# Softmax denominator: chunk sums lengthened from four to eight, with part of the adding moved from VectorE to GpSimd

A Trainium2 kernel in raw Bass, reviewed for correctness before it was run.

## The reference

~~~python
import numpy as np
import jax
import jax.numpy as jnp
def _softmax(x, axis=-1):
    return jax.nn.softmax(x, axis=axis)
def _gelu(x):
    return jax.nn.gelu(x, approximate=True)
def _silu(x):
    return jax.nn.silu(x)
def _sigmoid(x):
    return jax.nn.sigmoid(x)
def _layernorm(x, axis=-1, eps=1e-05):
    m = jnp.mean(x, axis=axis, keepdims=True)
    v = jnp.var(x, axis=axis, keepdims=True)
    return (x - m) / jnp.sqrt(v + eps)
def _scatter_add(tgt, idx, src, axis=0):
    return tgt.at[idx].add(src)
def _segment_sum(src, seg, n):
    return jax.ops.segment_sum(src, seg, n)
kernel_name = 'mk_seq_preln_d1_jaxref_r4_3aadac'
def setup_inputs(seed: int=0):
    np.random.seed(seed)
    _w = jnp.asarray
    def _L0_attn_setup():
        import jax, jax.numpy as jnp
        import numpy as np
        B, S, D = (4, 256, 512)
        H, G = (16, 2)
        HD = D // H
        def rotate_half(x):
            x1, x2 = (x[..., :x.shape[-1] // 2], x[..., x.shape[-1] // 2:])
            return jnp.concatenate([-x2, x1], axis=-1)
        key = jax.random.key(seed)
        ks = jax.random.split(key, 9)
        scale = 0.02
        return {'x': jax.random.normal(ks[0], (B, S, D), jnp.float32), 'wq': jax.random.normal(ks[1], (D, D), jnp.float32) * scale, 'bq': jnp.zeros((D,), jnp.float32), 'wk': jax.random.normal(ks[2], (D, G * HD), jnp.float32) * scale, 'bk': jnp.zeros((G * HD,), jnp.float32), 'wv': jax.random.normal(ks[3], (D, G * HD), jnp.float32) * scale, 'bv': jnp.zeros((G * HD,), jnp.float32), 'wo': jax.random.normal(ks[4], (D, D), jnp.float32) * scale, 'bo': jnp.zeros((D,), jnp.float32)}
    _L0_attn_in = _L0_attn_setup()
    def _L0_ffn_setup():
        import jax, jax.numpy as jnp
        import numpy as np
        E4M3_MAX = 448.0
        def _quant_e4m3(t):
            amax = jnp.max(jnp.abs(t)).astype(jnp.float32)
            scale = jnp.maximum(amax / E4M3_MAX, 1e-12)
            fp8 = (t.astype(jnp.float32) / scale).astype(jnp.float8_e4m3fn)
            return (fp8, scale)
        def _scaled_mm(a_fp8, b_fp8, sa, sb):
            acc = jnp.matmul(a_fp8.astype(jnp.float32), b_fp8.astype(jnp.float32))
            return (acc * (sa * sb)).astype(jnp.bfloat16)
        key = jax.random.key(seed)
        k1, k2 = jax.random.split(key)
        x = jax.random.normal(k1, (4, 512, 512), dtype=jnp.bfloat16)
        weight = (jax.random.normal(k2, (512, 512), dtype=jnp.bfloat16) * 0.02).astype(jnp.bfloat16)
        return {'x': x, 'weight': weight}
    _L0_ffn_in = _L0_ffn_setup()
    _d = {'L0_attn_x': _L0_attn_in['x'], 'L0_attn_wq': _L0_attn_in['wq'], 'L0_attn_bq': _L0_attn_in['bq'], 'L0_attn_wk': _L0_attn_in['wk'], 'L0_attn_bk': _L0_attn_in['bk'], 'L0_attn_wv': _L0_attn_in['wv'], 'L0_attn_bv': _L0_attn_in['bv'], 'L0_attn_wo': _L0_attn_in['wo'], 'L0_attn_bo': _L0_attn_in['bo'], 'L0_ffn_weight': _L0_ffn_in['weight']}
    _x0 = _d['L0_attn_x']
    _d['L0_attn_x'] = jax.random.normal(jax.random.fold_in(jax.random.key(seed), 1), (2, 2048, 512), dtype=_x0.dtype)
    del _x0
    return _d
def reference(L0_attn_x, L0_attn_wq, L0_attn_bq, L0_attn_wk, L0_attn_bk, L0_attn_wv, L0_attn_bv, L0_attn_wo, L0_attn_bo, L0_ffn_weight):
    def _L0_attn_ref(x, wq, bq, wk, bk, wv, bv, wo, bo):
        import jax, jax.numpy as jnp
        import numpy as np
        B, S, D = (4, 256, 512)
        H, G = (16, 2)
        HD = D // H
        def rotate_half(x):
            x1, x2 = (x[..., :x.shape[-1] // 2], x[..., x.shape[-1] // 2:])
            return jnp.concatenate([-x2, x1], axis=-1)
        b, s, d = x.shape
        hd = HD
        q = (x @ wq + bq).reshape(b, s, H, hd)
        k = (x @ wk + bk).reshape(b, s, G, hd)
        v = (x @ wv + bv).reshape(b, s, G, hd)
        inv_freq = 1.0 / 2500 ** (jnp.arange(0, hd, 2, dtype=jnp.float32) / hd)
        t = jnp.arange(s, dtype=jnp.float32)
        freqs = jnp.outer(t, inv_freq)
        freqs = jnp.concatenate([freqs, freqs], -1)
        sin = jnp.sin(freqs)[:, None, :]
        cos = jnp.cos(freqs)[:, None, :]
        q = q * cos + rotate_half(q) * sin
        q = q * hd ** (-0.5)
        k = k * cos + rotate_half(k) * sin
        reps = H // G
        k_exp = jnp.repeat(k, reps, axis=2)
        v_exp = jnp.repeat(v, reps, axis=2)
        scores = jnp.einsum('bqhd,bkhd->bhqk', q, k_exp) * hd ** (-0.5)
        attn = jax.nn.softmax(scores, axis=-1)
        out = jnp.einsum('bhqk,bkhd->bqhd', attn, v_exp).reshape(b, s, d)
        return out @ wo + bo
    def _L0_ffn_ref(x, weight):
        import jax, jax.numpy as jnp
        import numpy as np
        E4M3_MAX = 448.0
        def _quant_e4m3(t):
            amax = jnp.max(jnp.abs(t)).astype(jnp.float32)
            scale = jnp.maximum(amax / E4M3_MAX, 1e-12)
            fp8 = (t.astype(jnp.float32) / scale).astype(jnp.float8_e4m3fn)
            return (fp8, scale)
        def _scaled_mm(a_fp8, b_fp8, sa, sb):
            acc = jnp.matmul(a_fp8.astype(jnp.float32), b_fp8.astype(jnp.float32))
            return (acc * (sa * sb)).astype(jnp.bfloat16)
        w_fp8, w_scale = _quant_e4m3(weight)
        x2d = x.reshape(-1, x.shape[-1])
        x_fp8, x_scale = _quant_e4m3(x2d)
        out2d = _scaled_mm(x_fp8, w_fp8.T, x_scale, w_scale)
        return out2d.reshape(*x.shape[:-1], out2d.shape[-1])
    x = L0_attn_x
    x = x + _L0_attn_ref(_layernorm(x, axis=-1), L0_attn_wq, L0_attn_bq, L0_attn_wk, L0_attn_bk, L0_attn_wv, L0_attn_bv, L0_attn_wo, L0_attn_bo)
    x = x + _L0_ffn_ref(_layernorm(x, axis=-1), L0_ffn_weight)
    return x
_drawn_inputs = setup_inputs
def setup_inputs(seed=0):
    import zlib
    import numpy as np
    out = dict(_drawn_inputs(seed))
    spreads = {'L0_attn_bq': (0.0, 0.8),
     'L0_attn_bk': (0.0, 0.8),
     'L0_attn_bv': (0.0, 0.1),
     'L0_attn_bo': (0.0, 0.1)}
    factors = {'L0_attn_wq': 8.0, 'L0_attn_wk': 8.0, 'L0_attn_wv': 8.0}
    for name, (base, spread) in spreads.items():
        noise = np.random.default_rng([zlib.crc32(name.encode()), seed]).standard_normal(out[name].shape)
        drawn = base * np.exp(spread * noise) if base else spread * noise
        out[name] = jnp.asarray(drawn.astype(out[name].dtype))
    for name, factor in factors.items():
        out[name] = (out[name] * factor).astype(out[name].dtype)
    return out
~~~

## The kernel before

This version passed the check below.

Parts that the change does not touch are left out, as marked.

~~~python
from contextlib import ExitStack, contextmanager
import numpy as np
import concourse.bass as bass
from concourse import mybir
F32 = mybir.dt.float32
F32R = mybir.dt.float32r
BF16 = mybir.dt.bfloat16
U32 = mybir.dt.uint32
ALU = mybir.AluOpType
ACT = mybir.ActivationFunctionType
AX = mybir.AxisListType
ds = bass.ds
P = 128
EPS = 1e-5
E4M3_MAX = 448.0
class Steps:
    def __init__(self, eng, sem):
        self.eng, self.sem, self.base, self.k = eng, sem, 0, 0
    def did(self, ins):
        ins.then_inc(self.sem, 1)
        self.k += 1
    def settle(self, k=None):
        self.eng.wait_ge(self.sem, self.base + (self.k if k is None else k))
    @contextmanager
    def loop(self, count, per):
        base, k = self.base, self.k
        with self.eng.Fori(0, count) as i:
            self.base, self.k = base + k + i * per, 0
            yield i
            assert self.k == per, (self.k, per)
        self.base, self.k = base, k + count * per
def layer(nc, x, wq, bq, wk, bk, wv, bv, wo, bo, w_ffn, rope_cos, rope_sin, out):
    B, S, D = x.shape
    HD = rope_cos.shape[1]
    H, G = wq.shape[1] // HD, wk.shape[1] // HD
    KC = D // P
    NT = S // P
    T_ALL = B * NT
    QB = 512
    NQ = S // QB
    TQ = QB // P
    HG = H // G
    QUAD = P // HD
    NQUAD = HG // QUAD
    NC = S // P
    SUM = 4
    KVW = 2 * G * HD
    QKW = D + G * HD
    NR = QKW // HD
    SHIFT_ROW = 3 * HD
    SCALE = 1.0 / HD
    M_LIMIT = 40.0
    assert KC == 4 and QUAD == 4 and NQUAD == 2 and D == 512 and G == 2
    x_t = x.rearrange("b (t p) d -> p (b t) d", p=P)
    out_t = out.rearrange("b (t p) d -> (b t) p d", p=P)
    with ExitStack() as ctx:
        def sb(name, shape, dt):
            return ctx.enter_context(nc.sbuf_tensor(name, shape, dt))
        def psum(name, shape, dt):
            return ctx.enter_context(nc.psum_tensor(name, shape, dt))
        def sem(name):
            return ctx.enter_context(nc.semaphore(name))
# ... lines 63 to 93 left out
        RING = 4
        expo = work[:, 0:8192].rearrange("p (s n) -> p s n", s=2 * RING)
        w_in_place = w_in[:].rearrange("p k n -> p (k n)")
        sums = [work[:, 8192:10240], w_in_place[:, 0:4 * QB]]
        recip = w_in_place[:, 4 * QB:5 * QB]
        tops = work[:, 0:2048]
# ... lines 100 to 146 left out
        k_copied = sem("k_copied")
        waited = sem("waited")
        k_made = sem("k_made")
        xn_ready = sem("xn_ready")
# ... lines 151 to 161 left out
        q_hi = sem("q_hi")
        q_first_parted = sem("q_first_parted")
        q_parted = sem("q_parted")
        q_turned = sem("q_turned")
        q_stored = sem("q_stored")
        pre_scores = sem("pre_scores")
        pre_maxed = sem("pre_maxed")
        pre_turned = sem("pre_turned")
        neg_ready = sem("neg_ready")
        rows_ready = sem("rows_ready")
        shift_stored = sem("shift_stored")
        scores_ready = sem("scores_ready")
        exp_done = sem("exp_done")
        pv_done = sem("pv_done")
        adds_done = sem("adds_done")
        sums_used = sem("sums_used")
        acc_ready = sem("acc_ready")
        acc_copied = sem("acc_copied")
        recip_done = sem("recip_done")
        att_stored = sem("att_stored")
        att_copied = sem("att_copied")
        att_projected = sem("att_projected")
        res_added = sem("res_added")
        y_amax = sem("y_amax")
        y_amax_all = sem("y_amax_all")
        scale_ready = sem("scale_ready")
        y_normed = sem("y_normed")
        y_ready = sem("y_ready")
        y_turned = sem("y_turned")
        yt_stored = sem("yt_stored")
        ffn_done = sem("ffn_done")
        ffn_scaled = sem("ffn_scaled")
        final_ready = sem("final_ready")
        stats_done = sem("stats_done")
        stats2_done = sem("stats2_done")
        out_stored = [sem(f"out_stored{u}") for u in range(4)]
        block = ctx.enter_context(nc.Block())
        QUADS = NQ * NQUAD
        BQ = G * QUADS
        BODY = 8
        def exp_no(n, c, s):
            return n * (2 * NC) + (2 * c + s + 1)
        ADDS = 2 * (SUM - 1)
        def adds_no(n, c, s):
            return n * (NC // SUM * ADDS) + (c // SUM * ADDS + 2 * (max(c % SUM, 1) - 1) + s + 1)
        def built(n, b):
            return (n + b) * TQ + (TQ + 1)
        KEYS_AFTER = list(range(3, NT, 2))
        QUERIES_AFTER = [8, 10, 12, 14]
        PART_AFTER = [5, 7, 9, 11]
        EXP_AHEAD = 4
        AHEAD = 3
        COUNT_AT = [6, 10, 14]
        TURN_AT = [3, 6, 9, 12]
        ITEMS = []
        for c in range(NC):
            ITEMS += [(c, 0), (c, 1)] + ([(TURN_AT.index(c),)] if c in TURN_AT else [])
        assert len(ITEMS) % len(S_ps) == 0
        def slot(*item):
            return S_ps[ITEMS.index(item) % len(S_ps)]
        def wait_for_slot(eng, n, b, *item):
            before = ITEMS.index(item) - len(S_ps)
            m = n if before >= 0 else n - 1
            last = ITEMS[before]
            if len(last) == 2:
                eng.wait_ge(exp_done, m * (2 * NC) + (2 * last[0] + last[1] + 1 + EXP_AHEAD))
            else:
                eng.wait_ge(q_stored, (m + b + 1) * TQ + (last[0] + 2))
        def flat(a):
            return a.rearrange("p a n -> p (a n)")
        @block.sync
        def _(sp):
# ... lines 234 to 271 left out
        def _(pool):
# ... lines 273 to 277 left out
            step.did(pool.affine_select(out=ident[:], in_=ident[:], compare_op=ALU.not_equal, fill=1.0,
                                        base=0, pattern=[[-1, P]], channel_multiplier=1))
            step.settle()
            pool.tensor_copy(ident_bf[:], ident[:]).then_inc(consts_made, 1)
            def part(n, b, tt, start):
                u = tt % 2
                qs = q_split[:, u].rearrange("p h (s r n) -> p h s r n", s=2, r=2)
                q_new = q_rot[:, ds(start, QUAD * HD)].rearrange("p (h n) -> p h n", h=QUAD)[:, :, None, :]\
                    .broadcast_to([P, QUAD, 2, HD])
                pool.wait_ge(q_turned, (n + b + 1) * TQ + tt + 1)
                pool.sem_inc(waited, 1)
                pool.tensor_copy(qs[:, :, 0].bitcast(F32R), q_new).then_inc(q_hi, 1)
                pool.wait_ge(q_hi, n * TQ + tt + 1)
                pool.sem_inc(waited, 1)
                pool.tensor_tensor(qs[:, :, 1], q_new, qs[:, :, 0], ALU.subtract).then_inc(q_parted, 1)
            def build(n, b, f, quad):
                for tt in range(TQ):
                    part(n, b, tt, (f * TQ + tt) * (HG * HD) + quad * (QUAD * HD))
            def powers(first, n, k, parts):
                pool.wait_ge(var_ready, k + 1)
                pool.tensor_tensor(mom[:, 2, ds(first, n)], mom[:, 1, ds(first, n)], half[:, 0:n], ALU.pow)\
                    .then_inc(rstd_ready, 1)
                pool.wait_ge(rstd_ready, k + 1)
                pool.tensor_tensor(mom[:, 7, ds(first, n)], mom[:, 0, ds(first, n)],
                                   mom[:, 2, ds(first, n)], ALU.mult).then_inc(norm_ready, parts)
            for c in range(4):
                powers(c * (NT // 4), NT // 4, c, 1)
            pool.wait_ge(w_landed, 16 * 6)
            with pool.Fori(0, B) as b:
                with pool.Fori(0, NT // 2) as tp:
                    for u in range(2):
                        t = tp * 2 + u
                        T = b * NT + t
                        pool.wait_ge(xn_ready, T + 1)
                        tile = xs[:, ds(T, 1), :].rearrange("p a d -> p (a d)")
                        pool.tensor_tensor(tile, tile, b_out[:], ALU.add).then_inc(bias_added, 1)
                        pool.wait_ge(qk_ready, T + 1)
                        pool.wait_ge(tile_rotated, T + 1)
# ... lines 316 to 319 left out
                pool.wait_ge(norms_ready, b + 1)
                pool.sem_inc(waited, 1)
                pool.partition_all_reduce(bound[:, 2:4], bound[:, 0:2], P, bass.bass_isa.ReduceOp.max)\
                    .then_inc(norms_all, 1)
                pool.wait_ge(norms_all, b + 1)
                pool.tensor_tensor(bound[:, 4:6], bound[:, 2:4], plus_half[:], ALU.pow).then_inc(root_ready, 1)
                powers((b * NT + NT) % T_ALL, NT, b + 4, 4)
                with pool.Fori(0, G * NQ) as f:
                    for i in range(NQUAD):
                        n = b * BQ + f * NQUAD + i
                        pool.wait_ge(att_stored, n + 1)
                        build(n, b, f if i == 0 else (f + 1) % (G * NQ), 1 - i)
            pool.wait_ge(w_amax, 1)
            pool.partition_all_reduce(sc[:, 1:2], sc[:, 0:1], P, bass.bass_isa.ReduceOp.max)\
                .then_inc(w_amax_all, 1)
            pool.wait_ge(var_ready, B + 5)
            pool.tensor_tensor(mom[:, 2, :], mom[:, 1, :], half[:], ALU.pow).then_inc(rstd_ready, 1)
            pool.wait_ge(y_amax, 1)
            pool.partition_all_reduce(sc[:, 9:10], sc[:, 8:9], P, bass.bass_isa.ReduceOp.max)\
                .then_inc(y_amax_all, 1)
            with pool.Fori(0, T_ALL // 4) as t4:
                for u in range(4):
                    T = t4 * 4 + u
                    pool.wait_ge(ffn_scaled, T + 5)
                    pool.wait_ge(out_stored[u], t4 * 16 + 16)
                    pool.tensor_tensor(final[:, u], xs[:, ds(T, 1), :].rearrange("p a d -> p (a d)"),
                                       ffn_bf[:, u], ALU.add).then_inc(final_ready, 1)
        @block.vector
        def _(dve):
            step = Steps(dve, dve_step)
            def quantise(us):
# ... lines 351 to 354 left out
                for u in us:
                    step.did(dve.tensor_scalar(y_pow[:, u % 2], y_pow[:, u % 2], 2.0 ** -6, 1.5 * 2.0 ** 20,
                                               ALU.max, ALU.mult))
                step.settle()
                for u in us:
                    step.did(dve.tensor_tensor(y_sum[:, u % 2], y[:, u], y_pow[:, u % 2], ALU.add))
                step.settle()
                return [dve.tensor_tensor(y_q[:, u], y_sum[:, u % 2], y_pow[:, u % 2], ALU.subtract) for u in us]
            def scales(col):
                step.did(dve.tensor_scalar(sc[:, col + 1:col + 2], sc[:, col:col + 1], 1.0 / E4M3_MAX, 1e-12,
                                           ALU.mult, ALU.max))
                step.settle()
                step.did(dve.reciprocal(sc[:, col + 2:col + 3], sc[:, col + 1:col + 2]))
                step.settle()
            def moments(first, n):
                st = lambda k: stats[:, ds(first, n), k:k + 1].rearrange("p t a -> p (t a)")
                m = lambda k: mom[:, k, ds(first, n)]
                step.did(dve.tensor_tensor(m(0), st(1), st(4), ALU.add))
                step.did(dve.tensor_tensor(m(3), st(1), st(4), ALU.subtract))
                step.did(dve.tensor_tensor(m(4), st(2), st(5), ALU.add))
                step.settle()
                step.did(dve.tensor_scalar(m(0), m(0), -0.5, None, ALU.mult))
                step.did(dve.tensor_tensor(m(5), m(3), m(3), ALU.mult))
                step.did(dve.tensor_scalar(m(4), m(4), 1.0 / D, EPS, ALU.mult, ALU.add))
                step.settle()
                return dve.scalar_tensor_tensor(out=m(1), in0=m(5), scalar=0.25, in1=m(4),
                                                op0=ALU.mult, op1=ALU.add)
            for k, (signal, n) in enumerate([
                    (proj_read, 2), (projected, 2), (att_stored, 2), (res_added, 2), (xn_turned, 2),
                    (xnt_stored, 2), (tile_rotated, 2), (q_turned, 2), (q_stored, 1), (exp_done, EXP_AHEAD),
                    (pv_done, RING), (adds_done, ADDS), (acc_ready, 1), (acc_copied, 1), (recip_done, 1), (sums_used, 1), (y_turned, 4), (y_ready, 4),
                    (yt_stored, 4), (ffn_done, 4), (ffn_scaled, 4), (final_ready, 4), (out_stored[0], 16),
                    (out_stored[1], 16), (out_stored[2], 16), (out_stored[3], 16),
                    (k_stored, 1), (att_projected, 2)]):
                dve.memset(spare[:, k:k + 1], 0.0).then_inc(signal, n)
            step.did(dve.memset(ones[:], 1.0))
            step.did(dve.memset(neg_max[:], 0.0))
            step.did(dve.memset(one_row[:], 0.0))
            step.settle()
            step.did(dve.memset(one_row[SHIFT_ROW:SHIFT_ROW + 1, :], 1.0))
            def attention(b, general):
                def find_maxima(p, through):
                    for c in range(NC):
                        for s in range(2):
                            dve.wait_ge(pre_scores, exp_no(p, c, s))
                            top = tops[:, s * 1024:s * 1024 + 1024]
                            if c == 0:
                                dve.wait_ge(adds_done, ADDS + through * (NC // SUM * ADDS))
                                dve.tensor_copy(top, S_ps[s][:]).then_inc(pre_maxed, 1)
                            else:
                                dve.wait_ge(pre_maxed, exp_no(p, c - 1, s))
                                dve.tensor_tensor(top, S_ps[s][:], top, ALU.max).then_inc(pre_maxed, 1)
                    dve.wait_ge(pre_turned, p + 1)
                    for s in range(2):
                        dve.tensor_reduce(neg_max[:, SHIFT_ROW + 8 * s:SHIFT_ROW + 8 * s + 8],
                                          S_ps[s][:].rearrange("p (e n) -> p e n", e=8), AX.X, ALU.max,
                                          negate=True).then_inc(neg_ready, 1)
                def copy_out(n, place):
                    dve.wait_ge(q_parted, (n + 1) * TQ)
                    dve.wait_ge(pv_done, (n + 1) * NC + RING)
                    dve.tensor_copy(place, acc_ps[:]).then_inc(acc_copied, 1)
                def normalise(n, place):
                    dve.wait_ge(acc_ready, n + 2)
                    dve.reciprocal(recip, den_ps[:]).then_inc(recip_done, 1)
                    dve.wait_ge(recip_done, n + 2)
                    dve.wait_ge(acc_copied, n + 2)
                    dve.tensor_tensor(place, place, recip, ALU.mult).then_inc(att_stored, 1)
                with dve.Fori(0, G) as g:
                    gg = b * G + g
                    if general:
                        find_maxima(gg * (QUADS + 1), gg * QUADS)
                    with dve.Fori(0, NQ) as qb:
                        for i in range(NQUAD):
                            n = gg * QUADS + qb * NQUAD + i
                            place = lambda k: q_rot[:, ds(((g * NQ + qb) * NQUAD + k) * QB, QB)]
                            for c in range(NC):
                                if c % SUM == 0:
                                    continue
                                for s in range(2):
                                    e = c // SUM
                                    add = sums[e % 2][:, s * 1024:s * 1024 + 1024]
                                    dve.wait_ge(exp_done, exp_no(n, c, s) + EXP_AHEAD)
                                    if c % SUM == 1:
                                        if e == 1:
                                            dve.wait_ge(acc_ready, n + 1)
                                        else:
                                            dve.wait_ge(sums_used, n * (NC // SUM - 1) + max(e - 1, 0) + 1)
                                        a = expo[:, (2 * (c - 1) + s) % (2 * RING)]
                                    else:
                                        dve.wait_ge(adds_done, ADDS + adds_no(n, c - 1, s))
                                        a = add
                                    dve.tensor_tensor(add, a, expo[:, (2 * c + s) % (2 * RING)], ALU.add)\
                                        .then_inc(adds_done, 1)
                                if i == 1 and c == 1:
                                    normalise(n - 1, place(0))
                            if general:
                                find_maxima(n + gg + 1, n + 1)
                            copy_out(n, place(i))
                            if i == 1:
                                normalise(n, place(1))
            BATCH = 6 + 1 + 7 * NT + 5 + TQ
            def twice(a, h):
                return a[:, :, None, :].broadcast_to([P, h, 2, HD])
            heads = lambda a: a.rearrange("p (h n) -> p h n", n=HD)
            def take_stats(T):
# ... lines 460 to 468 left out
            with step.loop(B, BATCH) as b:
                step.did(dve.memset(norm2_max[:], 0.0))
                step.settle()
                dve.sem_inc(waited, 1)
                def add_bias(tt, t, T):
                    u = tt % 2
                    dve.wait_ge(projected, T + 3)
                    dve.tensor_tensor(qk_raw[:, u], proj_ps[u][:, 0:QKW], b_in[:, 0:QKW], ALU.add)\
                        .then_inc(qk_ready, 1)
                    dve.tensor_tensor(v_all[:, t, :],
                                      proj_ps[u][:, QKW:D + KVW], b_in[:, QKW:D + KVW], ALU.add)\
                        .then_inc(proj_read, 1)
                def rotate(tt, t, T):
# ... lines 482 to 491 left out
                    dve.wait_ge(squared, T + 1)
                    step.did(dve.tensor_reduce(norm2[:, 0:NR], heads(squares[:, u]), AX.X, ALU.add))
                    lengths = step.k
                    dve.wait_ge(cos_done, T + 1)
                    step.settle(sines)
                    k_new = rot_sin[:, D:QKW]
                    step.did(dve.tensor_tensor(k_new, rot_cos[:, u, D:QKW], rot_sin[:, D:QKW], ALU.add))
                    keys = step.k
                    step.settle(lengths)
                    step.did(dve.tensor_tensor(norm2_max[:], norm2_max[:], norm2[:, 0:NR], ALU.max))
                    step.did(dve.tensor_tensor(
                        q_rot[:].rearrange("p (g t n) -> p g t n", g=G, t=NT)[:, :, t:t + 1, :]
# ... lines 504 to 515 left out
                def part_first(tt):
                    qs = q_split[:, tt % 2].rearrange("p h (s r n) -> p h s r n", s=2, r=2)
                    q_new = twice(heads(q_rot[:, tt * (HG * HD):tt * (HG * HD) + QUAD * HD]), QUAD)
                    dve.wait_ge(q_turned, (b * (BQ + 1)) * TQ + tt + 1)
                    step.did(dve.tensor_copy(qs[:, :, 0].bitcast(F32R), q_new))
                    step.settle()
# ... lines 522 to 532 left out
                step.settle()
                dve.tensor_reduce(bound[:, 1:2], norm2_max[:, H:NR], AX.X, ALU.max).then_inc(norms_ready, 1)
                dve.wait_ge(stats_done, (b + 2) * NT)
                dve.sem_inc(waited, 1)
                moments((b * NT + NT) % T_ALL, NT).then_inc(var_ready, 1)
                dve.wait_ge(root_ready, b + 1)
# ... lines 539 to 547 left out
                dve.wait_ge(bound_ready, b + 1)
                dve.sem_inc(waited, 1)
                general = dve.value_load(small[0:1, 0:1], min_val=0, max_val=1) < 1
                with dve.If(general):
# ... lines 552 to 556 left out
                with dve.Fori(0, NT // 2) as tp:
                    for u in range(2):
                        T = b * NT + tp * 2 + u
                        tile = lambda: xs[:, ds(T, 1), :].rearrange("p a d -> p (a d)")
                        dve.wait_ge(att_projected, T + 3)
                        dve.wait_ge(bias_added, T + 1)
                        dve.tensor_tensor(tile(), X_ps[u][:], tile(), ALU.add).then_inc(res_added, 1)
                        dve.wait_ge(res_added, T + 3)
                        dve.bn_stats(stats[:, ds(T, 1), :].rearrange("p a k -> p (a k)"), tile()).then_inc(stats2_done, 1)
                        dve.tensor_reduce(amax[:, 0, ds(T, 1)], tile(), AX.X, ALU.max).then_inc(stats2_done, 1)
                        dve.tensor_reduce(amax[:, 1, ds(T, 1)], tile(), AX.X, ALU.min).then_inc(stats2_done, 1)
            dve.wait_ge(w_ffn_landed, 16)
# ... lines 569 to 590 left out
            step.settle()
            dve.tensor_reduce(sc[:, 8:9], amax[:].rearrange("p k t -> p (k t)"), AX.X, ALU.max,
                              apply_absolute_value=True).then_inc(y_amax, 1)
            quantise_weight(2)
# ... lines 595 to 601 left out
            with step.loop(T_ALL // 4, 4 * 3) as t4:
                for u in (0, 2):
                    T = t4 * 4 + u
                    dve.wait_ge(y_normed, T + 2)
                    dve.wait_ge(y_turned, T + 2)
                    for ins in quantise((u, u + 1)):
                        ins.then_inc(y_ready, 1)
                    dve.wait_ge(y_ready, T + 6)
        @block.scalar
        def _(act):
# ... lines 612 to 617 left out
            def attention(b, general):
# ... lines 619 to 624 left out
                with act.Fori(0, G) as g:
                    gg = b * G + g
                    act.wait_ge(acc_ready, gg * QUADS + 1)
                    act.activation(k_stack[:, 0, :], flat(k_stack[:, ds(g, 1), :]).bitcast(F32),
                                   ACT.Copy).then_inc(k_copied, 1)
                    if general:
                        act.wait_ge(k_copied, gg + 1)
                        act.activation(k_stack[SHIFT_ROW:P, 0, :],
                                       one_row[SHIFT_ROW:P, :].broadcast_to([P - SHIFT_ROW, S]),
                                       ACT.Copy).then_inc(k_made, 1)
                    act.wait_ge(proj_read, (b + 1) * NT + 2)
                    act.activation(v_cur[:], v_all[:, :, ds(g * HD, HD)], ACT.Copy).then_inc(kv_current, 1)
                    if general:
                        store_shift(gg * (QUADS + 1), 0)
                    with act.Fori(0, NQ) as qb:
                        for i in range(NQUAD):
                            n = gg * QUADS + qb * NQUAD + i
                            for c in range(NC):
                                act.wait_ge(pv_done, n * NC + c + 1)
                                for s in range(2):
                                    act.wait_ge(adds_done, adds_no(n, c, s))
                                    act.wait_ge(scores_ready, gg * AHEAD + exp_no(n, c, s))
                                    act.activation(expo[:, (2 * c + s) % (2 * RING)], slot(c, s)[:], ACT.Exp,
                                                   bias=shift[:], scale=SCALE).then_inc(exp_done, 1)
                                if c in TURN_AT:
                                    tt = TURN_AT.index(c)
                                    store_queries(slot(tt), (n + b + 1) * TQ + tt, tt, 1 - i)
                            if general:
                                store_shift(n + gg + 1, 1 - i)
            with act.Fori(0, B) as b:
                def normed(tt, T):
                    u = tt % 2
                    act.wait_ge(xn_turned, T + 1)
                    act.activation(xn[:, u], xs[:, ds(T, 1), :].rearrange("p a d -> p (a d)"), ACT.Identity,
                                   bias=mom[:, 7, ds(T, 1)], scale=mom[:, 2, ds(T, 1)]).then_inc(xn_ready, 1)
                def store_turned(tt, T):
# ... lines 661 to 677 left out
                for tt in range(NT + 3):
# ... lines 679 to 684 left out
                    if 2 <= tt <= NT + 1:
                        square(*at(tt - 2))
                        if tt - 2 in KEYS_AFTER:
                            store_keys(KEYS_AFTER.index(tt - 2))
                        if tt - 2 in QUERIES_AFTER:
                            k = QUERIES_AFTER.index(tt - 2)
                            store_queries(den_ps, b * (BQ + 1) * TQ + k, k, 0)
                store_keys(NT // 2 - 1)
                act.wait_ge(k_stored, (b + 1) * (NT // 2) + 1)
                act.wait_ge(bound_ready, b + 1)
                act.sem_inc(waited, 1)
                general = act.value_load(small[0:1, 0:1], min_val=0, max_val=1) < 1
                with act.If(general):
                    attention(b, True)
                with act.Else():
                    attention(b, False)
                    act.sem_inc(k_made, G)
                    act.sem_inc(shift_stored, G * (QUADS + 1) * 2)
                act.wait_ge(att_stored, (b + 1) * BQ + 2)
                with act.Fori(0, NQ) as qb:
                    for tt in range(TQ):
                        T = b * NT + qb * TQ + tt
# ... lines 707 to 718 left out
            def normed2(u, T, t):
                act.wait_ge(y_ready, T + 1)
                act.activation(y[:, u], xs[:, ds(t, 1), :].rearrange("p a d -> p (a d)"), ACT.Identity,
                               bias=mom[:, 5, ds(t, 1)], scale=mom[:, 6, ds(t, 1)]).then_inc(y_normed, 1)
            for u in range(4):
                normed2(u, u, u)
            with act.Fori(0, T_ALL // BODY) as tb:
                def store_y(tt):
                    T, u = tb * BODY + tt, tt % 4
                    act.wait_ge(y_turned, T + 5)
                    act.wait_ge(ffn_done, T + 1)
                    act.activation(y_t[:, u].rearrange("p k n -> p (k n)"), yt_ps[u].bitcast(BF16)[:, 0:D],
# ... lines 731 to 741 left out
        def _(pe):
            def attention(b, general):
                def scores_of(bank, s, i, c, rows):
                    for j in range(2):
                        mm = pe.matmul(bank[:, j * QB:(j + 1) * QB], k_stack[0:rows, 0, c * P:(c + 1) * P],
                                       q_stack[0:rows, i, 2 * s + j, :], start=True, stop=True)
                    return mm
                def find_maxima(p, i):
                    for c in range(NC):
                        for s in range(2):
                            if c:
                                pe.wait_ge(pre_maxed, exp_no(p, c - 1, s))
                            scores_of(S_ps[s], s, i, c, SHIFT_ROW).then_inc(pre_scores, 1)
                    pe.wait_ge(pre_maxed, exp_no(p, NC - 1, 1))
                    for e in range(16):
                        mm = pe.transpose(S_ps[e // 8][:, e % 8 * P:(e % 8 + 1) * P],
# ... lines 758 to 763 left out
                    mm.then_inc(rows_ready, 1)
                    pe.wait_ge(shift_stored, p * 2 + 2)
                def score(n, i, c, s):
                    wait_for_slot(pe, n, b, c, s)
                    scores_of(slot(c, s), s, i, c, P).then_inc(scores_ready, 1)
                def weigh(n, c):
                    pe.wait_ge(exp_done, exp_no(n, c, 1) + EXP_AHEAD)
                    if c == 0:
                        pe.wait_ge(acc_copied, n + 1)
                    for j in range(QUAD):
                        mm = pe.matmul(acc_ps[j * HD:(j + 1) * HD, :], v_cur[:, c, :],
                                       expo[:, (2 * c + j // 2) % (2 * RING), j % 2 * QB:(j % 2 + 1) * QB],
                                       start=(c == 0), stop=(c == NC - 1), tile_position=(0, j * HD))
                    mm.then_inc(pv_done, 1)
                def count(n, e):
                    pe.wait_ge(adds_done, ADDS + adds_no(n, e * SUM + SUM - 1, 1))
                    if e == 0:
                        pe.wait_ge(recip_done, n + 1)
                    for j in range(QUAD):
                        mm = pe.matmul(den_ps[j * HD:(j + 1) * HD, :], ones[:],
                                       sums[e % 2][:, j * QB:(j + 1) * QB],
                                       start=(e == 0), stop=(e == NC // SUM - 1), tile_position=(0, j * HD))
                    mm.then_inc(acc_ready if e == NC // SUM - 1 else sums_used, 1)
                with pe.Fori(0, G) as g:
                    gg = b * G + g
                    first = gg * QUADS
                    pe.wait_ge(q_stored, built(first, b))
                    pe.wait_ge(k_copied, gg + 1)
                    pe.wait_ge(kv_current, gg + 1)
                    if general:
                        pe.wait_ge(exp_done, first * (2 * NC) + EXP_AHEAD)
                        pe.sem_inc(waited, 1)
                        pe.wait_ge(k_made, gg + 1)
                        find_maxima(gg * (QUADS + 1), 0)
                    for k in range(AHEAD):
                        score(first, 0, k // 2, k % 2)
                    with pe.Fori(0, NQ) as qb:
                        for i in range(NQUAD):
                            n = first + qb * NQUAD + i
                            score(n, i, 1, 1)
                            if i == 1:
                                count(n - 1, NC // SUM - 1)
                            for c in range(NC):
                                if c == NC - 2:
                                    pe.wait_ge(q_stored, built(n + 1, b))
                                    if general:
                                        pe.wait_ge(exp_done, (n + 1) * (2 * NC) + EXP_AHEAD)
                                        pe.sem_inc(waited, 1)
                                        find_maxima(n + gg + 1, 1 - i)
                                ahead = (n, i, c + 2) if c + 2 < NC else (n + 1, 1 - i, c + 2 - NC)
                                score(*ahead, 0)
                                weigh(n, c)
                                if c < NC - 1:
                                    score(*ahead, 1)
                                if c in COUNT_AT:
                                    count(n, COUNT_AT.index(c))
                                if c + 2 in TURN_AT:
                                    tt = TURN_AT.index(c + 2)
                                    pe.wait_ge(q_parted, n * TQ + tt + 1)
                                    wait_for_slot(pe, n, b, tt)
                                    turn_queries(slot(tt), tt)
                            if i == 1:
                                count(n, NC // SUM - 1)
            def turn_queries(bank, tt):
                for h in range(QUAD):
# ... lines 829 to 831 left out
            with pe.Fori(0, B) as b:
# ... lines 833 to 850 left out
                pe.wait_ge(w_in_landed, (b + 1) * 48)
                pe.sem_inc(waited, 1)
                def turn_keys(j):
                    pe.wait_ge(tile_rotated, b * NT + 2 * j + 4)
                    pe.sem_inc(waited, 1)
                    pe.wait_ge(k_stored, b * (NT // 2) + j + 1)
                    for t in range(2):
# ... lines 858 to 863 left out
                for tt in range(NT):
# ... lines 865 to 869 left out
                    if tt in QUERIES_AFTER:
                        k = QUERIES_AFTER.index(tt)
                        pe.wait_ge(q_first_parted, b * TQ + k + 1)
                        pe.wait_ge(q_stored, b * (BQ + 1) * TQ + k + 1)
                        turn_queries(den_ps, k)
                turn_keys(NT // 2 - 1)
                pe.wait_ge(bound_ready, b + 1)
                pe.sem_inc(waited, 1)
                general = pe.value_load(small[0:1, 0:1], min_val=0, max_val=1) < 1
                with pe.If(general):
# ... lines 880 to 886 left out
                with pe.Fori(0, NT // 2) as tp:
                    for u in range(2):
                        T = b * NT + tp * 2 + u
# ... lines 890 to 904 left out
            with pe.Fori(0, T_ALL // BODY) as tb:
                def turn_y(tt):
                    T, u = tb * BODY + tt, tt % 4
                    pe.wait_ge(y_ready, T + 5)
                    pe.wait_ge(yt_stored, T + 1)
                    for k in range(KC):
                        mm = pe.transpose(yt_ps[u].bitcast(BF16)[:, k * P:(k + 1) * P],
                                          y_q[:, u, k * P:(k + 1) * P], ident_bf[:])
                    mm.then_inc(y_turned, 1)
                def multiply(tt):
                    T, u = tb * BODY + tt, tt % 4
# ... lines 916 to 926 left out
def kernel(**inputs):
# ... lines 928 to 938 left out
    args = [nc.dram_tensor(n, a.shape, mybir.dt.from_np(a.dtype), kind="ExternalInput").ap()
            for n, a in arrays.items()]
    shape = arrays["L0_attn_x"].shape
    result = nc.dram_tensor("result", shape, F32, kind="ExternalOutput").ap()
# ... lines 943 to 946 left out
~~~

## The change

The denominators of the softmax are built by adding exponential tiles chunk by chunk and then summing over partitions with a matmul against ones. The change lengthens each running sum from four chunks to eight, which halves the counting matmuls. It also hands two of every fourteen adds to GpSimd, interleaved with the query splitting that engine already does. A shared helper, `wait_added`, maps each add to the semaphore of the engine that performs it.

~~~diff
--- before.py
+++ after.py
@@ -42,9 +42,10 @@
     HG = H // G
     QUAD = P // HD
     NQUAD = HG // QUAD
     NC = S // P
-    SUM = 4
+    SUM = 8
+    POOL_ADDS = [(3, 1), (6, 1)]
     KVW = 2 * G * HD
     QKW = D + G * HD
     NR = QKW // HD
     SHIFT_ROW = 3 * HD
@@ -173,8 +174,9 @@
         scores_ready = sem("scores_ready")
         exp_done = sem("exp_done")
         pv_done = sem("pv_done")
         adds_done = sem("adds_done")
+        pool_added = sem("pool_added")
         sums_used = sem("sums_used")
         acc_ready = sem("acc_ready")
         acc_copied = sem("acc_copied")
         recip_done = sem("recip_done")
@@ -200,19 +202,28 @@
         BQ = G * QUADS
         BODY = 8
         def exp_no(n, c, s):
             return n * (2 * NC) + (2 * c + s + 1)
-        ADDS = 2 * (SUM - 1)
-        def adds_no(n, c, s):
-            return n * (NC // SUM * ADDS) + (c // SUM * ADDS + 2 * (max(c % SUM, 1) - 1) + s + 1)
+        links = [(c, s) for c in range(NC) if c % SUM for s in range(2)]
+        POOL_LINKS = [link for link in links if (link[0] % SUM, link[1]) in POOL_ADDS]
+        DVE_LINKS = [link for link in links if link not in POOL_LINKS]
+        def wait_added(eng, n, c, s):
+            if c < 0:
+                n, c = n - 1, c + NC
+            link = (max(c, c // SUM * SUM + 1), s)
+            if link in POOL_LINKS:
+                eng.wait_ge(pool_added, (n + 1) * len(POOL_LINKS) + (POOL_LINKS.index(link) + 1))
+            else:
+                eng.wait_ge(adds_done, (n + 1) * len(DVE_LINKS) + (DVE_LINKS.index(link) + 1))
         def built(n, b):
             return (n + b) * TQ + (TQ + 1)
         KEYS_AFTER = list(range(3, NT, 2))
         QUERIES_AFTER = [8, 10, 12, 14]
         PART_AFTER = [5, 7, 9, 11]
         EXP_AHEAD = 4
+        PARTS_BY = [0, 0, 4, 7]
         AHEAD = 3
-        COUNT_AT = [6, 10, 14]
+        COUNT_AT = [10]
         TURN_AT = [3, 6, 9, 12]
         ITEMS = []
         for c in range(NC):
             ITEMS += [(c, 0), (c, 1)] + ([(TURN_AT.index(c),)] if c in TURN_AT else [])
@@ -289,11 +300,22 @@
                 pool.tensor_copy(qs[:, :, 0].bitcast(F32R), q_new).then_inc(q_hi, 1)
                 pool.wait_ge(q_hi, n * TQ + tt + 1)
                 pool.sem_inc(waited, 1)
                 pool.tensor_tensor(qs[:, :, 1], q_new, qs[:, :, 0], ALU.subtract).then_inc(q_parted, 1)
+            def add(n, c, s):
+                pool.wait_ge(exp_done, exp_no(n, c, s) + EXP_AHEAD)
+                wait_added(pool, n, c - 1, s)
+                pool.sem_inc(waited, 1)
+                total = sums[c // SUM % 2][:, s * 1024:s * 1024 + 1024]
+                pool.tensor_tensor(total, total, expo[:, (2 * c + s) % (2 * RING)], ALU.add)\
+                    .then_inc(pool_added, 1)
             def build(n, b, f, quad):
+                done = 0
                 for tt in range(TQ):
                     part(n, b, tt, (f * TQ + tt) * (HG * HD) + quad * (QUAD * HD))
+                    while done < len(POOL_LINKS) and (tt == TQ - 1 or POOL_LINKS[done][0] <= PARTS_BY[tt + 1]):
+                        add(n, *POOL_LINKS[done])
+                        done += 1
             def powers(first, n, k, parts):
                 pool.wait_ge(var_ready, k + 1)
                 pool.tensor_tensor(mom[:, 2, ds(first, n)], mom[:, 1, ds(first, n)], half[:, 0:n], ALU.pow)\
                     .then_inc(rstd_ready, 1)
@@ -381,9 +403,9 @@
                                                 op0=ALU.mult, op1=ALU.add)
             for k, (signal, n) in enumerate([
                     (proj_read, 2), (projected, 2), (att_stored, 2), (res_added, 2), (xn_turned, 2),
                     (xnt_stored, 2), (tile_rotated, 2), (q_turned, 2), (q_stored, 1), (exp_done, EXP_AHEAD),
-                    (pv_done, RING), (adds_done, ADDS), (acc_ready, 1), (acc_copied, 1), (recip_done, 1), (sums_used, 1), (y_turned, 4), (y_ready, 4),
+                    (pv_done, RING), (adds_done, len(DVE_LINKS)), (pool_added, len(POOL_LINKS)), (acc_ready, 1), (acc_copied, 1), (recip_done, 1), (sums_used, 1), (y_turned, 4), (y_ready, 4),
                     (yt_stored, 4), (ffn_done, 4), (ffn_scaled, 4), (final_ready, 4), (out_stored[0], 16),
                     (out_stored[1], 16), (out_stored[2], 16), (out_stored[3], 16),
                     (k_stored, 1), (att_projected, 2)]):
                 dve.memset(spare[:, k:k + 1], 0.0).then_inc(signal, n)
@@ -398,9 +420,10 @@
                         for s in range(2):
                             dve.wait_ge(pre_scores, exp_no(p, c, s))
                             top = tops[:, s * 1024:s * 1024 + 1024]
                             if c == 0:
-                                dve.wait_ge(adds_done, ADDS + through * (NC // SUM * ADDS))
+                                dve.wait_ge(adds_done, (through + 1) * len(DVE_LINKS))
+                                dve.wait_ge(pool_added, (through + 1) * len(POOL_LINKS))
                                 dve.tensor_copy(top, S_ps[s][:]).then_inc(pre_maxed, 1)
                             else:
                                 dve.wait_ge(pre_maxed, exp_no(p, c - 1, s))
                                 dve.tensor_tensor(top, S_ps[s][:], top, ALU.max).then_inc(pre_maxed, 1)
@@ -430,19 +453,21 @@
                             for c in range(NC):
                                 if c % SUM == 0:
                                     continue
                                 for s in range(2):
+                                    if (c, s) in POOL_LINKS:
+                                        continue
                                     e = c // SUM
                                     add = sums[e % 2][:, s * 1024:s * 1024 + 1024]
                                     dve.wait_ge(exp_done, exp_no(n, c, s) + EXP_AHEAD)
                                     if c % SUM == 1:
-                                        if e == 1:
+                                        if (e - 2) % (NC // SUM) == NC // SUM - 1:
                                             dve.wait_ge(acc_ready, n + 1)
                                         else:
                                             dve.wait_ge(sums_used, n * (NC // SUM - 1) + max(e - 1, 0) + 1)
                                         a = expo[:, (2 * (c - 1) + s) % (2 * RING)]
                                     else:
-                                        dve.wait_ge(adds_done, ADDS + adds_no(n, c - 1, s))
+                                        wait_added(dve, n, c - 1, s)
                                         a = add
                                     dve.tensor_tensor(add, a, expo[:, (2 * c + s) % (2 * RING)], ALU.add)\
                                         .then_inc(adds_done, 1)
                                 if i == 1 and c == 1:
@@ -641,9 +666,9 @@
                             n = gg * QUADS + qb * NQUAD + i
                             for c in range(NC):
                                 act.wait_ge(pv_done, n * NC + c + 1)
                                 for s in range(2):
-                                    act.wait_ge(adds_done, adds_no(n, c, s))
+                                    wait_added(act, n, c - RING, s)
                                     act.wait_ge(scores_ready, gg * AHEAD + exp_no(n, c, s))
                                     act.activation(expo[:, (2 * c + s) % (2 * RING)], slot(c, s)[:], ACT.Exp,
                                                    bias=shift[:], scale=SCALE).then_inc(exp_done, 1)
                                 if c in TURN_AT:
@@ -775,9 +800,9 @@
                                        expo[:, (2 * c + j // 2) % (2 * RING), j % 2 * QB:(j % 2 + 1) * QB],
                                        start=(c == 0), stop=(c == NC - 1), tile_position=(0, j * HD))
                     mm.then_inc(pv_done, 1)
                 def count(n, e):
-                    pe.wait_ge(adds_done, ADDS + adds_no(n, e * SUM + SUM - 1, 1))
+                    wait_added(pe, n, e * SUM + SUM - 1, 1)
                     if e == 0:
                         pe.wait_ge(recip_done, n + 1)
                     for j in range(QUAD):
                         mm = pe.matmul(den_ps[j * HD:(j + 1) * HD, :], ones[:],
~~~

## The check

The check is the build for the chip, then a run in the instruction-level simulator with its race detector on. The run must end, and the outputs must be finite and agree with the reference within bounds. The ways it can end:

A. it passes
B. a data race: two accesses to the same memory (SBUF, PSUM or DRAM) that nothing orders, a PSUM bank conflict among them
C. a semaphore race: a wait that different increments can meet, or an increment or clear that is not ordered with a wait and can change what the wait sees
D. deadlock or hang: instructions wait on each other for ever, whether the build finds the cycle, the simulator stops, or the run times out
E. NaN or inf turns up in an output or on the way
F. wrong values: finite, but they differ from the reference by more than the check allows
G. a read of memory that was never written or still holds another tile's data, or an access out of bounds
H. the build refuses the kernel: no space, an operand or instruction that the hardware rules do not allow, or a check of the builder such as low-precision accumulation
I. the chip stops the program with an error

## The review, before the run

Constants: NC=16, SUM=8 and RING=4, with two sums per `n`. There are 28 links: `POOL_LINKS` = (3,1), (6,1), (11,1), (14,1), and 24 `DVE_LINKS`.

**Semaphore counts.** `adds_done` starts at 24 and gains 24 per `n`. `pool_added` starts at 4 and gains 4. `wait_added` asks for `(n + 1) * len + index + 1`, which is exactly the value after that link. For `c < 0` it steps back to `n-1`, and at n=0 the primed counts satisfy it. DVE and Pool both issue in list order. Pool's first real increment follows ACT's n=0, c=2, s=1 wait on `pool_added >= 4`, so it cannot stand in for the priming.

**`expo` reuse.** Chunks c and c+4 share a slot. ACT waits `wait_added(act, n, c - RING, s)` plus `pv_done`.
- c=4 and c=5 both map to link 1, which reads chunks 0 and 1. c=12 maps to link 9.
- Pool's reads (3,1), (6,1), (11,1), (14,1) are guarded at c=7, 10, 15 and at c=2 of the next `n`.

All are covered.

**`sums` chain.** Each link waits for its predecessor on either engine: (3,1) on Pool waits for DVE (2,1), and DVE (4,1) waits for `pool_added`. `count` waits for (7,1) or (15,1). Both are DVE links, both come after their s=0 twin, and both chain from Pool's last add.

**`sums` reuse.** For e=0, `sums_used >= n + 1` means count(n-1,0) has finished. For e=1, `(e - 2) % 2 == 1` selects `acc_ready >= n + 1`, meaning count(n-1,1) has finished. The `start`/`stop` flags become e=0/e=1. `recip_done` still guards `den_ps`.

**Deadlock.** This is the riskiest area, because Pool is in order and now mixes two jobs. Its order is part0, part1, add3, part2, add6, part3, add11, add14.
- part0 and part1 need turns 2 and 3 of the previous `n`. part2 needs turn 0 (PE step 1), and part3 needs turn 1 (step 4).
- weigh(7) at PE step 7 needs exp(7,1), hence add3, which needs only part1, exp(3,1) and DVE (2,1). Turn 2 at step 7 needs part2, after add3.
- weigh(10) needs exp(10,1), hence add6, hence part2, hence turn 0 at step 1.
- Turn 3 at step 10 comes after count(n,0), which needs (7,1). That needs add6 and exp(7,1), both already reachable.
- exp(15,1) needs add11, which needs part3 and turn 1 at step 4.
- Pool's `att_stored >= n + 1` needs normalise(n-2). For even `n` that runs at DVE c=1 of n-1 and needs no Pool add of that iteration beyond those already queued.
- Slot waits such as score(11,0) on the stored turn 2 stay behind what they depend on.

No cycle found.

**General branch.** DVE's `find_maxima` waits for `(through + 1)` times both lengths, so every Pool read finishes before `tops` overwrites slots 0 and 1. PE's wait for all exps of `n` at c=14 needs add11, which is reachable. Pool has no branch, so its counts hold on both paths.

**End of a batch.** `sums[1]` lies in `w_in`, which is reloaded in lines left out. Any wait on `acc_ready` or `att_stored` covers Pool transitively through (15,1).

**Build.** The priming list grows from 28 to 29 entries, each using a column of `spare`, whose width is not shown. A width of exactly 28 would go out of bounds. Pool's in-place `tensor_tensor` has a precedent in the `b_out` add. Its dtype on `work` is not visible, but Pool already writes F32R in `part`. An increment of 24 is smaller than the existing 36 on `shift_stored`, although that one is a `sem_inc`. `PARTS_BY[tt + 1]` is short-circuited at the last `tt`.

**Numerics.** Seven roundings replace three per sum, then 128 partitions are summed. The effect is small.

**Least trust:** Pool's in-order mix of `part` and `add` in `build`; after that, the unseen width of `spare`.

A 80, B 4, C 2, D 5, E 1, F 3, G 1, H 4, I 0.
Forecast: A.

## The result

The version passed the check.

## Why

**Counts.** `links` has 28 entries. `POOL_LINKS` is (3,1), (6,1), (11,1), (14,1), and the other 24 are `DVE_LINKS`. The priming line gives `(adds_done, len(DVE_LINKS)), (pool_added, len(POOL_LINKS))`, and each `n` adds 24 and 4 more. So `(n + 1) * len(...) + (index + 1)` is reached exactly when that link's add has finished. At `n = 0` a negative `c` asks for at most the primed value, so nothing waits for an add that never existed.

**Ring slots.** `expo` holds four chunks, so exp of chunk c overwrites chunk c-4. `wait_added(act, n, c - RING, s)` names that chunk. Chunks 0 and 8 have no link of their own, and `max(c, c // SUM * SUM + 1)` sends them to links 1 and 9, which read them. Pool's four reads are covered at c = 7, 10, 15 and at c = 2 of the next `n`.

The old form, `adds_done` against `adds_no(n, c, s)`, looked back exactly one sum. That matched the ring only because `SUM` and `RING` were both 4. Kept with `SUM = 8` and its own priming of `ADDS = 14`, it would look back eight chunks. ACT could then overwrite a chunk not yet added, since `pv_done` covers only the matmul's read. That variant was not run.

**Running sum.** `total` passes from DVE to Pool and back. Pool's `add` waits `wait_added(pool, n, c - 1, s)`, and DVE's next link waits `wait_added(dve, n, c - 1, s)`. A new sum starts only after the previous sum in its buffer was counted: `sums_used >= n + 1` for e = 0, `acc_ready >= n + 1` for e = 1. `count` waits for (7,1) or (15,1). Both are DVE links behind Pool's last add of that sum, and DVE issues the s = 0 twin first.

**Order on Pool.** `PARTS_BY` gives part0, part1, add(3,1), part2, add(6,1), part3, add(11,1), add(14,1). On PE, turn 2 comes at c = 7 and needs part2. Turn 3 comes at c = 10 and needs part3. Neither part stands behind an add that needs a later PE step: add(3,1) and add(6,1) need nothing that PE issues after c = 4.

Had the last entry of `PARTS_BY` been 14, Pool's part3 would stand behind add(14,1). On PE, turn 3 at c = 10 comes before the scores of chunk 14 at c = 12. Turn 3 would wait for part3, part3 for add(14,1), and that for exp(14,1), whose scores PE had not issued. That deadlock was not run.

**Fewer counts.** `COUNT_AT = [10]` leaves one mid-loop count. `start=(e == 0)` and `stop=(e == NC // SUM - 1)` now fall on e = 0 and e = 1. `recip_done` still guards `den_ps`.

**Not settled.** The result does not say whether the `general` branch ran, so its ordering rests on reading. The priming list has 29 entries. The width of `spare` is not printed, and the pass shows only that the check did not object. No timing is shown, so a gain in speed is unproved.

## On a chip

The simulator pass leaves open how the Pool adds and the DVE adds share SBUF: the Trainium skill's SBUF page says a VectorE instruction with two SBUF inputs contends with a GpSimd instruction that reads SBUF, and that the loser blocks fully. By that page this costs time rather than correctness. No chip run is shown.

## The review in hindsight

The forecast of A was right. The deciding step was the deadlock trace: it wrote out Pool's in-order mix (part0, part1, add3, part2, add6, part3, add11, add14) and set every entry but add14 against a PE step that feeds it or waits for it. The second deciding step was checking `expo` reuse against `c - RING`, including links 1 and 9 for chunks 0 and 8.

The review settled `pool_added` priming with a real argument. Pool's first increment follows ACT's wait for 4, so a Pool add cannot stand in for a priming increment.

Its open points, the width of `spare` and the unseen dtypes, lay in lines left out and were rightly kept as small chances. It did not note that the old ACT wait depended on `SUM` equalling `RING`. That would have shown why this line had to change, but it does not alter the conclusion.

## What to carry to other kernels

When the length of an accumulation changes, check every wait that looked back by one sum. A reuse guard should be written in the ring's depth, because the two may have been equal only by chance. When an in-order engine takes on a second job, write its merged instruction order and check that no older duty stands behind work that needs a later step of the engine waiting on it. When one chain is split over two semaphores, recount the priming and the per-trip increments of each.
